# A change to a kernel

A Trainium2 kernel in Tile. Each change is traced through the code before it is run; then its result is given, and at the end why.

## The inputs

From the reference program:

~~~python
kernel_name = 'mk_adj_resnorm_d4_adj_64_10cda7'
~~~

The reference program's inputs, by name, type and shape:

~~~text
x: float32 [4096, 64]
adj: float32 [4096, 4096]
L0_gnn_weight: float32 [4, 64, 64]
L1_gnn_W_gat: float32 [64, 64]
L1_gnn_a_gat: float32 [128, 1]
L1_gnn_w_ih_e: float32 [192, 128]
L1_gnn_w_hh_e: float32 [192, 64]
L1_gnn_b_ih_e: float32 [192]
L1_gnn_b_hh_e: float32 [192]
L1_gnn_w_ih_n: float32 [192, 64]
L1_gnn_w_hh_n: float32 [192, 64]
L1_gnn_b_ih_n: float32 [192]
L1_gnn_b_hh_n: float32 [192]
L2_gnn_weight: float32 [64, 64]
L2_gnn_bias: float32 [64]
L3_gnn_weight: float32 [64, 64]
L3_gnn_bias: float32 [64]
~~~

## The kernel

This version passes the check below. Parts that the changes do not touch are left out, as marked.

~~~python
import math
from contextlib import ExitStack
import concourse.bass as bass
import concourse.tile as tile
from concourse import mybir
from concourse.masks import make_identity
from concourse._compat import with_exitstack
F32 = mybir.dt.float32
F32R = mybir.dt.float32r
BF16 = mybir.dt.bfloat16
U16 = mybir.dt.uint16
MASK = mybir.dt.float8e4
# ... lines 13 to 15 left out
PSUM = bass.MemoryType.PSUM
# ... lines 17 to 41 left out
def gnn4_kernel(
# ... lines 43 to 46 left out
    w_cheb: bass.AP,
    w_gat: bass.AP,
    a_gat: bass.AP,
# ... lines 50 to 57 left out
    w_dec: bass.AP,
    b_dec: bass.AP,
    w_hyp: bass.AP,
    b_hyp: bass.AP,
    out: bass.AP,
):
    nc = tc.nc
    P = 128
    N, F = x.shape
    NB = N // P
    GB = 4
    GW = GB * P
    NG = NB // GB
    CB = 4
    NCH = NB // CB
    H3 = 3 * F
    const = ctx.enter_context(tc.tile_pool(name="const", bufs=1))
    keep = ctx.enter_context(tc.tile_pool(name="keep", bufs=1))
    sm = ctx.enter_context(tc.tile_pool(name="sm", bufs=2))
    dram = ctx.enter_context(tc.tile_pool(name="dram", bufs=1, space=DRAM))
    def gcols(g):
        return slice(g * GW, (g + 1) * GW)
    staying = ctx.enter_context(ExitStack())
    staying_p = staying.enter_context(tc.tile_pool(name="staying", bufs=2, side="right"))
    front = ctx.enter_context(ExitStack())
    front_p = front.enter_context(tc.tile_pool(name="front", bufs=1, side="right"))
    going = ctx.enter_context(ExitStack())
    going_p = going.enter_context(tc.tile_pool(name="going", bufs=2))
    five = (going_p, going_p, staying_p, staying_p, front_p)
    places = []
    def row_tile(name):
        places.append(name)
        return five[(len(places) - 1) % 5].tile([P, GB, CB * P], F32, name=name, tag="raw")
    def load_raw(g, c):
        raw = row_tile("raw")
# ... lines 93 to 101 stand in the diff
    nc.vector.tensor_copy(identb, ident)
    not_ident = const.tile([P, P], F32, name="not_ident")
    nc.vector.tensor_scalar(not_ident, ident, -1.0, 1.0, ALU.mult, ALU.add)
    neg_inf = const.tile([P, 1], F32, name="neg_inf")
    nc.vector.memset(neg_inf, NEG_INF)
    one_col = const.tile([P, 1], F32, name="one_col")
    nc.vector.memset(one_col, 1.0)
    pair = const.tile([P, F], F32, name="pair")
    nc.vector.tensor_tensor(pair, ident[:, 0:F], ident[:, F:P], ALU.add)
    HP = P // 2
    QG = 4
    follow = const.tile([P, HP], BF16, name="follow")
    with tc.tile_pool(name="tri", bufs=1) as tri_p:
        tri = tri_p.tile([P, P], F32, name="tri")
        nc.vector.memset(tri, 1.0)
        nc.gpsimd.affine_select(
            out=tri, in_=tri, pattern=[[-1, P]], compare_op=ALU.is_gt, fill=0.0, base=0, channel_multiplier=1
        )
        lower, upper = slice(0, HP), slice(HP, P)
        nc.vector.scalar_tensor_tensor(
            follow[lower, :], ident[lower, lower], -float(MAX_NEIGH), tri[lower, lower], ALU.mult, ALU.add
        )
        nc.vector.tensor_scalar(tri[upper, :], tri[upper, :], -1.0, 1.0, ALU.mult, ALU.add)
        nc.vector.scalar_tensor_tensor(
            follow[upper, :], ident[upper, upper], float(MAX_NEIGH), tri[upper, upper], ALU.mult, ALU.add
        )
    nat_a = keep.tile([P, NB, F], F32, name="nat_a")
    tr_a = keep.tile([P, N], F32, name="tr_a")
    tr_x = tr_a[:, 0 : N // 2].rearrange("p (m n) -> p m n", n=P)
    def parts_tile(name):
        return keep.tile([P, NB, 2 * F], F32, name=name, tag="parts")
    before = parts_tile("before").rearrange("p b f -> p (b f)").rearrange("p (q k i) -> p q k i", q=2, k=CB)
    now = {}
    diag = keep.tile([P, NB], F32, name="diag")
    deg = keep.tile([P, NB], F32, name="deg")
    n2 = keep.tile([P, NB], F32, name="n2")
    no_negative = keep.tile([1, 1], mybir.dt.int32, name="no_negative")
# ... lines 139 to 169 stand in the diff
        nc.gpsimd.memset(t[:, :, F - 1], 1.0)
        nc.scalar.copy(t[:, :, 0 : F - 1], nat_a[:, gblocks(g), 0 : F - 1])
    def turn_pairs(pool, g):
        t = ones_in[g]
        ps = pool.tile([P, GB // 2, P], F32, name="post", tag="post")
        for m in range(GB // 2):
            in_order(nc.tensor.transpose(ps[:, m, :], t[:, 2 * m : 2 * m + 2, :].rearrange("p b f -> p (b f)"), ident))
        nc.scalar.copy(tr_x[:, g * GB // 2 : (g + 1) * GB // 2, :], ps)
    def split(g, src, w, sp_hi, sp_mid, sp_lo):
        gs, src = gblocks(g), src[:, :, 0:w]
        rest = sm.tile([P, GB, F], F32, name="sp_rest", tag="t0")[:, :, 0:w]
        nc.vector.tensor_copy(sp_hi[:, gs, 0:w], src)
        nc.vector.tensor_tensor(rest, src, sp_hi[:, gs, 0:w], ALU.subtract)
        nc.vector.tensor_copy(sp_mid[:, gs, 0:w], rest)
        nc.vector.tensor_tensor(rest, rest, sp_mid[:, gs, 0:w], ALU.subtract)
        nc.vector.tensor_copy(sp_lo[:, gs, 0:w], rest)
    def split_two(src, two):
        w = src.shape[2]
        high, rest = two[:, :, 0:w], two[:, :, F : F + w]
        nc.vector.tensor_copy(high.bitcast(F32R), src)
        nc.vector.tensor_tensor(rest.bitcast(F32R), src, high, ALU.subtract)
    def over_rows(t, n=F):
        return t.unsqueeze(2).to_broadcast([P, GB, n])
    def layernorm(dst, y, by_ln=False, by_scale=False):
# ... lines 194 to 212 left out
        if by_scale:
            nc.vector.scalar_tensor_tensor(s, mv[:, :, 0], -1.0, r, ALU.mult, ALU.mult)
            for b in range(GB):
                nc.scalar.activation(dst[:, b, :], y[:, b, :], AF.Identity, bias=s[:, b : b + 1], scale=r[:, b : b + 1])
            return
        nc.vector.tensor_tensor(dst, y, over_rows(mv[:, :, 0]), ALU.subtract)
        nc.vector.tensor_tensor(dst, dst, over_rows(r), ALU.mult)
    def layernorm_steps(dst, y, by_ln):
# ... lines 221 to 235 left out
        def normed():
            r = sm.tile([P, GB], F32, name="ln_r")
            nc.vector.reciprocal(r, s)
            nc.vector.tensor_tensor(r, ve, r, ALU.mult)
            nc.vector.tensor_tensor(s, s, r, ALU.add)
            nc.vector.reciprocal(r, s)
            nc.vector.tensor_scalar_mul(r, r, 2.0)
            nc.vector.tensor_tensor(dst, y, over_rows(mv[:, :, 0]), ALU.subtract)
            nc.vector.tensor_tensor(dst, dst, over_rows(r), ALU.mult)
        return spread_of, root, normed
    def centre(g):
        gs = gblocks(g)
        mean = sm.tile([P, GB], F32, name="mean")
        nc.vector.tensor_reduce(mean, nat_a[:, gs, 0:F], AX.X, ALU.add)
        nc.vector.tensor_scalar_mul(mean, mean, -1.0 / F)
        nc.vector.tensor_tensor(nat_a[:, gs, 0:F], nat_a[:, gs, 0:F], over_rows(mean), ALU.add)
    wg = const.tile([F, F], F32, name="wg")
    wd = const.tile([P, F], F32, name="wd")
    wh = const.tile([F, F], F32, name="wh")
# ... lines 255 to 271 stand in the diff
    whh_e = const.tile([P, GC + 4], F32, name="whh_e")
    whh_n = const.tile([P, GC], F32, name="whh_n")
    wq_signed = const.tile([P, 2, H3], F32, name="wq_signed")
    def attention_weights(wp, wps):
        HQ = H3 // 2
        raws = {
            name: wp.tile([HQ, 2, F], F32, name=f"raw_{name}") for name in ("ihp", "ihm", "ihn", "hhe", "hhn")
        }
        rows = {name: wp.tile([F + 1, H3], F32, name=f"row_{name}") for name in ("hhe", "hhn")}
        states = {name: wp.tile([P, GC + 4], F32, name=f"state_{name}") for name in ("hhe", "hhn")}
        twice = wp.tile([P, P], F32, name="twice")
        acol = wp.tile([F, 2], F32, name="acol")
        wih_n = wp.tile([F, H3], F32, name="wih_n")
# ... lines 285 to 299 stand in the diff
            lambda: [load_raw_weights("ihn", w_ih_n, 0), load_raw_weights("hhe", w_hh_e, 0)],
            lambda: [load_raw_weights("hhn", w_hh_n, 0), load_rest()],
            lambda: load_biases("hhe", b_ih_e, b_hh_e),
            lambda: load_biases("hhn", b_ih_n, b_hh_n),
        ]
        def turned(name):
            ps = wps.tile([F, H3], F32, name=f"turned_{name}", tag="post")
            for t in range(2):
                in_order(nc.tensor.transpose(ps[:, t * HQ : (t + 1) * HQ], raws[name][:, t, :], ident[0:HQ, 0:HQ]))
            return ps
        def leave_out(w):
            in_order(nc.vector.tensor_scalar(w[:, 0 : F - 1], w[:, 0 : F - 1], w[:, F - 1 : F], None, ALU.subtract))
            in_order(nc.vector.memset(w[:, F - 1 : F], 0.0))
        def first_input(name, dst):
            ps = turned(name)
            for q in range(2):
                nc.scalar.copy(dst[q * F : (q + 1) * F, 0:H3], ps)
        def second_input():
            nc.scalar.copy(wih_n, turned("ihn"))
        def both_halves():
            nc.gpsimd.memset(twice, 0.0)
            for q in range(2):
                nc.vector.tensor_copy(twice[0:F, q * F : (q + 1) * F], ident[0:F, 0:F])
                nc.vector.memset(twice[F : F + 1, (q + 1) * F - 1 : (q + 1) * F], 1.0)
        def leave(name):
            for t in range(2):
                leave_out(raws[name][:, t, :])
        def state_turned(name):
            ps, dst = turned(name), states[name]
            in_order(nc.scalar.copy(dst[0:F, F:H3], ps[:, 0 : 2 * F]))
            in_order(nc.scalar.copy(dst[0:F, 0:F], ps[:, 2 * F : H3]))
        def state(name, to):
            dst = states[name]
            row = rows[name][F : F + 1, :]
            in_order(nc.vector.tensor_tensor(dst[F : F + 1, F:H3], dst[F : F + 1, F:H3], row[:, 0 : 2 * F], ALU.add))
            in_order(nc.vector.tensor_copy(dst[F : F + 1, 0:F], row[:, 2 * F : H3]))
            in_order(nc.vector.tensor_scalar_mul(dst[:, 0:F], dst[:, 0:F], 0.5))
        def state_twice(name, to):
            w, dst = to.shape[1], states[name]
            ps = wps.tile([P, w], F32, name=f"state_ps_{name}", tag="post")
            in_order(nc.tensor.matmul(ps, lhsT=twice, rhs=dst[:, 0:w], start=True, stop=True))
            in_order(nc.scalar.copy(to, ps))
        def turned_gat():
            ps = wps.tile([F, F], F32, name="wgt_ps", tag="post")
            in_order(nc.tensor.transpose(ps, wg, ident[0:F, 0:F]))
            nc.scalar.copy(wgt, ps)
        def gat_and_cell():
            ps = wps.tile([F, H3], F32, name="wq_ps", tag="post")
            in_order(nc.tensor.matmul(ps, lhsT=wgt, rhs=wih_n, start=True, stop=True))
            for q in range(2):
                nc.scalar.copy(wq_signed[q * F : (q + 1) * F, q, :], ps)
            leave_out(wgt)
        def score_weights():
            ps = wps.tile([F, 2], F32, name="wa_ps", tag="post")
            in_order(nc.tensor.matmul(ps, lhsT=wgt, rhs=acol, start=True, stop=True))
# ... lines 355 to 359 left out
            for q in range(2):
                half = slice(q * F, (q + 1) * F)
                nc.vector.tensor_copy(wih_pp[half, H3 : H3 + 2], wa_two[:, 0, :])
                nc.vector.tensor_copy(wih_mm[half, H3 : H3 + 2], wa_two[:, 1, :])
            nc.vector.tensor_copy(wih_pp[0:F, H3 + 2 : H3 + 3], ident[0:F, F - 1 : F])
            nc.vector.tensor_copy(wih_mm[0:F, H3 + 3 : H3 + 4], ident[0:F, F - 1 : F])
        return loads, [
# ... lines 367 to 373 left out
        at = pool.tile([P, CB, GW], F32, name="at1", tag=tag)
        nc.sync.dma_start(at, adj_t[g][:, c * CB : (c + 1) * CB, :])
        return at
    def keep_mask(queue, mask, g, c):
        queue.dma_start(mask_t[g][:, c * CB : (c + 1) * CB, :].bitcast(F32), mask.bitcast(F32))
# ... lines 379 to 381 left out
    third_rows = sum(([NG - 1 - i, i] for i in range(NG // 2)), [])
    last_row = third_rows[-1]
    def normed_third(g, t_h, ps_p):
        gs = gblocks(g)
        o = ps_p.tile([P, GB, P], F32, name="post", tag="post")
        for b in range(GB):
            nc.tensor.transpose(o[:, b, :], t_h[:, cols(b)], ident)
        y = sm.tile([P, GB, F], F32, name="y0", tag="y")
        nc.vector.tensor_tensor(y, o[:, :, 0:F], nat_a[:, gs, :], ALU.add)
        nc.vector.tensor_tensor(y, o[:, :, F:P], y, ALU.add)
        layernorm(nat_a[:, gs, 0:F], y)
        centre(g)
        split_two(nat_a[:, gs, 0 : F - 1], now["parts"][:, gs, :])
    with tc.tile_pool(name="acc", bufs=1) as acc_p, tc.tile_pool(
        name="cols0", bufs=4
    ) as cols_p, tc.tile_pool(name="kept0", bufs=1) as kept_p, tc.tile_pool(name="diag0", bufs=2) as diag_p, tc.tile_pool(
        name="ps_t0", bufs=3, space=PSUM
    ) as ps_t, tc.tile_pool(name="ps_a0", bufs=1, space=PSUM) as ps_a, tc.tile_pool(
        name="ps_p0", bufs=2, space=PSUM
    ) as ps_p:
# ... lines 402 to 419 stand in the diff
        def halves(ps, k, rhs, jb, first, last):
            q = jb % 2
            in_order(nc.tensor.matmul(
                ps[q * F : (q + 1) * F, :], lhsT=cheb_n[:, jb, k, :], rhs=rhs,
                start=first, stop=last, skip_group_check=True,
            ))
        def both(ps, k, rhs, jb, first, last):
            in_order(nc.tensor.matmul(ps, lhsT=cheb_n[:, jb, k : k + 2, :], rhs=rhs, start=first, stop=last))
        def out_of(ps, name):
            t = acc_p.tile([P, GW], F32, name=name, tag=name if name == "t_h" else "tcol", bufs=2)
            nc.scalar.copy(t, ps)
            return t
        def new_post(w=F):
            return ps_p.tile([P, GB, w], F32, name="post", tag="post")
        def twice_into(to, t, g):
            if g > NG // 2:
                o = new_post(P)
                for b in range(GB):
                    in_order(nc.tensor.transpose(o[:, b, :], t[:, cols(b)], ident))
                ways = (o[:, :, 0:F], o[:, :, F:P])
            else:
                o = new_post()
                for b in range(GB):
                    in_order(nc.tensor.matmul(o[:, b, :], lhsT=t[:, cols(b)], rhs=pair, start=True, stop=True))
# ... lines 444 to 446 left out
        dpart = acc_p.tile([P, NG, NCH, GB], F32, name="dpart")
        lows = acc_p.tile([P, NG * NCH], F32, name="lows")
# ... lines 449 to 451 left out
        def after_first(g, t_h, w_ps, diag_at):
            gs = gblocks(g)
            d_ps = ps_a.tile([P, GW], F32, name="d_ps")
            t_d = acc_p.tile([P, GW], F32, name="t_d", tag="tcol", bufs=2)
            if g:
                in_order(nc.vector.tensor_tensor(t_h[0:F, :], w_ps[0:F, :], t_h[0:F, :], ALU.add))
                nc.scalar.copy(t_w[g % 2][F:P, :], w_ps[F:P, :])
            def first():
                twice_into(cheb_n[:, gs, 1, :], t_h, g)
            def on_diagonal():
                for k in range(CB):
                    halves(d_ps, 1, diag_at[:, k, :], g * GB + k, k < 2, k >= 2)
                if g:
                    in_order(nc.vector.tensor_tensor(t_d, d_ps, t_w[g % 2], ALU.add))
                else:
                    nc.scalar.copy(t_d, d_ps)
            def second():
                twice_into(cheb_n[:, gs, 2, :], t_d, g)
            def taken_off():
                nc.gpsimd.tensor_tensor(nat_a[:, gs, :], nat_a[:, gs, :], cheb_n[:, gs, 1, :], ALU.subtract)
            return [first, on_diagonal, second, taken_off]
# ... lines 473 to 480 stand in the diff
                aside[n].insert(1, lambda g=NG - 2 - n: turned_x(g))
# ... lines 482 to 487 stand in the diff
        for g in range(NG):
            h_ps = ps_a.tile([P, GW], F32, name="h_ps")
            w_ps = ps_a.tile([P, GW], F32, name="w_ps") if g else None
            row = {}
            for c in reversed(range(NCH)):
                raw = first_raw.pop() if first_raw else load_raw(g, c)
                if g == NG - 1 and 4 <= c < g:
                    at = kept_p.tile([P, CB, GW], F32, name="at", tag="at") if c == g - 1 else before[:, c - 4]
                else:
                    at = (diag_p if c == g else cols_p).tile([P, CB, GW], F32, name="at", tag="at")
                for k in range(CB):
                    jb = c * CB + k
                    tp = ps_t.tile([P, GW], F32, name="tp", tag="tp")
                    for b in range(GB):
                        in_order(nc.tensor.transpose(tp[:, cols(b)], raw[:, b, cols(k)], ident))
                        if g * GB + b == jb:
                            scrap = sm.tile([P, P], F32, name="scrap")
                            in_order(nc.vector.scalar_tensor_tensor(
                                scrap, raw[:, b, cols(k)], 1.0, ident, ALU.mult, ALU.mult,
                                accum_out=diag[:, jb : jb + 1],
                            ))
                    nc.scalar.copy(at[:, k, :], tp)
# ... lines 510 to 513 left out
                def tile_before(h_ps=h_ps, w_ps=w_ps, c=c, at=at, g=g, row=row):
                    for k in range(CB):
# ... lines 516 to 518 left out
                        else:
                            halves(h_ps, 0, at[:, k, :], jb, c == NCH - 1 and k < 2, c == g and k >= CB - 2)
# ... lines 521 to 525 left out
                if aside:
                    for work in aside.pop(0):
# ... lines 528 to 530 left out
                n = g * NCH + c
                in_order(nc.vector.tensor_reduce(lows[:, n : n + 1], raw.rearrange("p b j -> p (b j)"), AX.X, ALU.min))
                if g == NG - 1 or (g == NG - 2 and c == g):
# ... lines 534 to 543 left out
        low_ps = ps_p.tile([1, 1], F32, name="low_ps", tag="post")
# ... lines 545 to 549 left out
            at = free.tile([P, CB, GW], F32, name="at", tag="at" if free in (cols_p, kept_p) else "raw") if free else row_tile("at")
            nc.sync.dma_start(at, adj_t[g][:, c * CB : (c + 1) * CB, :])
            return at
        def after_second(g, ps):
            gs = gblocks(g)
            t_v = out_of(ps, "t_v")
            o = new_post(P)
            for b in range(GB):
                nc.tensor.transpose(o[:, b, :], t_v[:, cols(b)], ident)
            to = cheb_n[:, gs, 2, :]
            nc.vector.scalar_tensor_tensor(to, o[:, :, 0:F], 2.0, to, ALU.mult, ALU.add)
            nc.vector.tensor_tensor(nat_a[:, gs, :], o[:, :, F:P], nat_a[:, gs, :], ALU.add)
        held = {}
        def third_sums(g, ps):
            if g == last_row:
                nc.scalar.copy(sum_last, ps)
# ... lines 566 to 576 left out
        for g in reversed(range(NG - 1)):
            ps = ps_a.tile([P, GW], F32, name="pass2", tag=("h_ps", "w_ps")[g % 2])
            for c in reversed(range(g + 1, NCH)):
                at = load0(g, c)
                for k in range(CB):
                    both(ps, 1, at[:, k, :], c * CB + k, c == NCH - 1 and k == 0, c == g + 1 and k == CB - 1)
# ... lines 583 to 588 left out
        for g in range(NG):
            nc.vector.tensor_reduce(
                deg[:, gblocks(g)], dpart[:, g, :, :].rearrange("p c b -> p b c"), AX.X, ALU.add
# ... lines 592 to 594 left out
        for m, g in enumerate(third_rows):
            ps = ps_a.tile([P, GW], F32, name="pass3", tag=("h_ps", "w_ps")[m % 2])
            row = list(reversed(range(g + 1)))
# ... lines 598 to 616 left out
        with_at = [load1(pool, NG - 1, c, "raw") for c, pool in enumerate((staying_p, staying_p, front_p))]
# ... lines 618 to 622 left out
    tr_c = tr_x
    nat_b = tr_a[:, N // 2 : N].rearrange("p (b f) -> p b f", b=NB)
    middle = ctx.enter_context(ExitStack())
    late = middle.enter_context(tc.tile_pool(name="late", bufs=1))
    sup_two, over_two = [late.tile([P, NB, 2 * F], BF16, name=name) for name in ("sup_two", "over_two")]
    sup_lo, over_lo = [late.tile([P, NB, F], BF16, name=name) for name in ("sup_lo", "over_lo")]
    turns_of = [list(range(NG - QG, NG)), list(range(NG - QG))]
    def load2(to, groups, c):
        bs = slice(c * CB, (c + 1) * CB)
        further = slice(c * CB + 1, (c + 1) * CB + 1)
        for q, g in enumerate(groups):
            nc.sync.dma_start(to[q][0:HP, :, :], mask_t[g][HP:P, bs, :])
            nc.sync.dma_start(to[q][HP:P, :, :], mask_t[g][0:HP, further, :])
        for q, g in enumerate(groups):
            nc.sync.dma_start(to[QG + q], mask_t[g][:, bs, :])
# ... lines 638 to 645 left out
        for at in with_at[:2] for n in range(QG)
# ... lines 647 to 649 left out
    def group_end(g, Q, nb, tl, sums, a_t, wq, by_ln=False):
# ... lines 651 to 659 left out
        xg = nat_a[:, gblocks(g), 0:F]
        got = {}
        def blocks(h):
            return [slice(b, b + nb) for b in range(2 * h, 2 * h + 2, nb)]
        def new(ps_p):
            return ps_p.tile([P, nb, GW], F32, name="post", tag="post")
        def gates(ps_p, h, whh, w, pairs):
            for bs in blocks(h):
                got[bs.start] = ps = new(ps_p)
                for i in range(nb):
                    b = bs.start + i
                    half = slice(b % 2 * F, b % 2 * F + F)
                    in_order(nc.tensor.matmul(
                        ps[:, i, 0:w], lhsT=tr_x[half, (g * GB + b) // 2, :], rhs=whh[half, :],
                        start=True, stop=(not pairs)
                    ))
                for i in range(nb):
                    b = bs.start + i
                    for m, (t, wt) in enumerate(pairs):
                        in_order(nc.tensor.matmul(
                            ps[:, i, F:w], lhsT=t[:, cols(b)], rhs=wt, start=False, stop=(m == len(pairs) - 1)
                        ))
        def edge_gates(ps_p, h):
            gates(ps_p, h, whh_e, GC + 4, sums)
        def edge_tanh(ps_p, h):
            for bs in blocks(h):
                nc.scalar.activation(rz[:, bs, :], got[bs.start][:, :, F:H3], AF.Tanh, scale=0.5)
        def edge_rest(ps_p, h):
            for bs in blocks(h):
                ps = got.pop(bs.start)
                nc.vector.tensor_copy(e[:, bs, :], ps[:, :, GC : GC + 4])
                nc.vector.scalar_tensor_tensor(n[:, bs, :], rz[:, bs, 0:F], 1.0, ps[:, :, 0:F], ALU.add, ALU.mult)
                nc.vector.tensor_tensor(n[:, bs, :], n[:, bs, :], ps[:, :, H3:GC], ALU.add)
        def node_gates(ps_p, h):
            gates(ps_p, h, whh_n, GC, ())
        def node_sum(ps_p, h):
            for bs in blocks(h):
                nc.vector.tensor_tensor(gin[:, bs, :], gin[:, bs, :], got[bs.start][:, :, F:GC], ALU.add)
        def node_tanh(ps_p, h):
            hs = slice(2 * h, 2 * h + 2)
            nc.scalar.activation(rz[:, hs, :], gin[:, hs, 0 : 2 * F], AF.Tanh, scale=0.5)
        def node_rest(ps_p, h):
            for bs in blocks(h):
                ps = got.pop(bs.start)
                nc.vector.scalar_tensor_tensor(n[:, bs, :], rz[:, bs, 0:F], 1.0, ps[:, :, 0:F], ALU.add, ALU.mult)
            hs = slice(2 * h, 2 * h + 2)
# ... lines 706 to 708 left out
        def new_state(dst):
            nc.vector.tensor_tensor(dst, xg, n, ALU.subtract)
            nc.vector.scalar_tensor_tensor(dst, rz[:, :, F : 2 * F], 1.0, dst, ALU.add, ALU.mult)
            nc.vector.scalar_tensor_tensor(dst, dst, 0.5, n, ALU.mult, ALU.add)
        def scores(ps_p):
# ... lines 714 to 718 left out
            nc.vector.tensor_scalar(has, has, 1.0, -NEG_INF, ALU.subtract, ALU.mult)
# ... lines 720 to 726 left out
            for q in range(Q):
                nc.vector.tensor_tensor(s[:, :, q], s[:, :, q], top, ALU.subtract)
# ... lines 729 to 748 left out
        def gathered(ps_p, h):
            for bs in blocks(h):
                got[bs.start] = ps = new(ps_p)
                for i in range(nb):
                    in_order(nc.tensor.matmul(
                        ps[:, i, 0 : Q * H3], lhsT=a_t[:, cols(bs.start + i)], rhs=wq[:, 0:Q, :], start=True, stop=True
                    ))
        def shared(ps_p, h):
            for bs in blocks(h):
                ps = got.pop(bs.start)
                for i in range(nb):
                    b = bs.start + i
# ... lines 761 to 767 left out
        def summed(ps_p):
            got["y"] = y = sm.tile([P, GB, F], F32, name="y1", tag="y")
            nc.vector.tensor_tensor(edge, edge, node, ALU.add)
            for b in range(GB):
                jb = g * GB + b
                nc.vector.scalar_tensor_tensor(
                    y[:, b, :], edge[:, b, :], diag[:, jb : jb + 1], nat_a[:, jb, 0:F], ALU.mult, ALU.add
                )
        def normed(part):
            def step(ps_p):
                if part == 0:
                    got["norm"] = layernorm_steps(nat_b[:, gblocks(g), :], got["y"], by_ln)
# ... lines 780 to 782 left out
        def decay_parts(ps_p):
            split(g, nat_b[:, gblocks(g), :], F, sup_two[:, :, 0:F], sup_two[:, :, F : 2 * F], sup_lo)
            nc.vector.tensor_tensor(
                nat_b[:, gblocks(g), :], nat_b[:, gblocks(g), :], bd.unsqueeze(1).to_broadcast([P, GB, F]), ALU.add
            )
        def decay_copies(ps_p):
            for there, here in ((over_two, sup_two), (over_lo, sup_lo)):
                for q in range(2):
                    nc.gpsimd.dma_start(
                        there[(1 - q) * HP : (2 - q) * HP, gblocks(g), :], here[q * HP : (q + 1) * HP, gblocks(g), :]
# ... lines 793 to 816 left out
    def attention(signed, cols_p, sg, tl, ps_a, ps_p):
# ... lines 818 to 820 left out
        there = {n: at for n, at in enumerate(with_at)}
        def load(n):
# ... lines 823 to 838 left out
        def masks(n):
            g, c = order[n]
            load(n)
            at = there[n]
            if c == g:
                whole_mask(n)
                for k in range(CB):
                    in_order(nc.vector.tensor_tensor(at[:, k, cols(k)], at[:, k, cols(k)], not_ident, ALU.mult))
# ... lines 847 to 862 left out
        def wide(ps, two, c):
            for k in range(CB):
                jb = c * CB + k
                for q in range(Q):
                    in_order(nc.tensor.matmul(
                        ps[q], lhsT=parts[:, jb, :].bitcast(F32R), rhs=two[q][:, k, :].bitcast(F32R),
                        start=(jb == 0), stop=(jb == NB - 1),
                    ))
        def weighed(ps, of, c):
            for k in range(CB):
                for q in range(2) if signed else (k % 2,):
                    in_order(nc.tensor.matmul(
                        ps[q * F : (q + 1) * F, :], lhsT=nat_a[:, c * CB + k, 0:F],
                        rhs=of[q if signed else 0][:, k, :],
                        start=(c == 0 and k < 3 - Q), stop=(c == NCH - 1 and k >= CB - 3 + Q), skip_group_check=True,
# ... lines 878 to 884 left out
        order = [(g, c) for g in reversed(range(NG)) for c in range(NCH)]
        lead = 0 if signed else 2
        if not signed:
            for n in range(5):
                load(n)
        ahead = [masks(n) for n in range(lead)]
        steps = [nothing, nothing, lambda ps_p: put_ones(last_row), lambda ps_p: turn_pairs(ps_p, last_row)]
        for n, (g, c) in enumerate(order):
            if n == 0:
                normed_third(last_row, sum_last, ps_p)
            if not signed:
                load(n + 4)
                if n + 5 < len(order) - 3:
                    load(n + 5)
# ... lines 899 to 903 left out
            two, of = ahead.pop(0)
            work = [
                lambda: wide(wide_ps, two, c),
                lambda: weighed(a_ps, of, c),
            ]
            if c % 2 and c < NCH - 1:
# ... lines 910 to 916 left out
            if (g, c) == (0, 4):
                load2(first_masks, turns_of[0], NCH - 1)
            if c == NCH - 1:
                w_t = [tl.tile([P, GW], F32, name=f"p_t{q}") for q in range(Q)] if g else last_p
                a_t = tl.tile([P, GW], F32, name="a_t") if g else last_a
                nc.scalar.copy(w_t[0], wide_ps[0])
                if signed:
                    nc.vector.tensor_copy(w_t[1], wide_ps[1])
                nc.scalar.copy(a_t, a_ps)
# ... lines 926 to 930 left out
    for signed in (False, True):
        with cmp.Else() if signed else tc.If(all_positive > 0) as block:
            cmp = block
            with tc.tile_pool(name="cols1", bufs=3 if not signed else 2) as cols_p, tc.tile_pool(name="sign1", bufs=1) as sg, tc.tile_pool(
                name="tail1", bufs=1
            ) as tl, tc.tile_pool(name="ps_a1", bufs=1 if signed else 2, space=PSUM) as ps_a, tc.tile_pool(
# ... lines 937 to 941 left out
    nat_c = some[:, N // 2 : N].rearrange("p (b f) -> p b f", b=NB)
    tr_o = some[:, 0 : N // 4].bitcast(BF16).rearrange("p (m n) -> p m n", n=P)
    inside = const.tile([P, NB], F32, name="inside")
    rabs = const.tile([P, NB], F32, name="rabs")
    left = {}
    def prepare(two):
        bs = slice(two[0] * GB, (two[1] + 1) * GB)
        c, r = inside[:, bs], rabs[:, bs]
        nc.vector.tensor_scalar(c, n2[:, bs], -1.0, 1.0, ALU.mult, ALU.add)
# ... lines 951 to 953 left out
        nc.vector.tensor_tensor(
            nat_c[:, bs, 0 : F - 1], nat_a[:, bs, 0 : F - 1], r.unsqueeze(2).to_broadcast([P, 2 * GB, F - 1]), ALU.mult
        )
        nc.vector.scalar_tensor_tensor(nat_c[:, bs, F - 1], n2[:, bs], 1.0, r, ALU.add, ALU.mult)
        for g in two:
            left[g] = sides = sm.tile([P, GB, F], F32, name="sides", tag="o_sb")
            nc.gpsimd.memset(sides, 0.0)
            nc.vector.tensor_scalar(sides[:, :, 0], inside[:, gblocks(g)], 0.0, None, ALU.is_ge)
            nc.vector.tensor_scalar(sides[:, :, 1], inside[:, gblocks(g)], 0.0, None, ALU.is_lt)
    def turn_prepared(ps_p, g):
        ps = ps_p.tile([P, 2 * GB // 2, P], F32, name="post", tag="post")
        ms = slice(g * GB // 2, (g + 1) * GB // 2)
        for n, t in enumerate((nat_c[:, gblocks(g), :], left.pop(g))):
            for m in range(GB // 2):
                two = t[:, 2 * m : 2 * m + 2, :].rearrange("p b f -> p (b f)")
                nc.tensor.transpose(ps[:, n * GB // 2 + m, :], two, ident)
        nc.vector.tensor_copy(tr_c[:, ms, :], ps[:, 0 : GB // 2, :])
        nc.scalar.copy(tr_o[:, ms, :], ps[:, GB // 2 : GB, :])
    def constants3():
        to_right = const.tile([P, 2, P], F32, name="to_right", tag="whh_n")
        to_other = const.tile([P, 2, P], BF16, name="to_other", tag="wih_mm")
        spread = const.tile([P, F + 1], F32, name="spread", tag="whh_e")
        wh_x = const.tile([P, 2, F], F32, name="wh_x", tag="wih_pp")
        w = sm.tile([P, F], F32, name="w_right", tag="scrap")
        not_last = sm.tile([P, 1], F32, name="not_last", tag="low")
        nc.vector.tensor_scalar(not_last, pair[:, F - 1 : F], -1.0, 1.0, ALU.mult, ALU.add)
        nc.vector.tensor_scalar(w[:, 0 : F - 1], pair[:, 0 : F - 1], 1.0, -4.0 * SCALE, ALU.add, ALU.mult)
        nc.vector.tensor_scalar(w[:, 0 : F - 1], w[:, 0 : F - 1], not_last, None, ALU.mult)
        nc.vector.tensor_scalar_mul(w[:, F - 1 : F], pair[:, F - 1 : F], SCALE)
# ... lines 983 to 985 left out
        for q in range(2):
            half = slice(q * F, (q + 1) * F)
            two = slice(q * F, q * F + 2)
            for c in range(2):
                nc.vector.tensor_copy(to_right[half, q, c * F : (c + 1) * F], w[half, :])
                for n in range(2):
                    k = q * F + 1 - n
                    nc.vector.tensor_scalar_mul(
                        to_other[two, q, c * F + n : c * F + n + 1], ident[two, k : k + 1], OPPOSITE
                    )
        nc.vector.tensor_copy(spread[:, 0 : F - 1], pair[:, 0 : F - 1])
        nc.vector.tensor_scalar(spread[:, F - 1 : F], pair[:, F - 1 : F], -1.0, None, ALU.add)
        nc.vector.tensor_copy(spread[:, F : F + 1], pair[:, F - 1 : F])
        return to_right, to_other, spread, wh_x
    decayed = {}
    def ends(two):
        bs = slice(two[0] * GB, (two[1] + 1) * GB)
        x2 = nat_a[:, bs, 0:F]
# ... lines 1004 to 1008 left out
        def over_all(t):
            return t.unsqueeze(2).to_broadcast([P, 2 * GB, F])
        def summed(ps_p):
            o = ps_p.tile([P, GB, 2 * F], F32, name="post", tag="post")
            for b in range(GB):
                for q, g in enumerate(two):
                    nc.tensor.matmul(
                        o[:, b, q * F : (q + 1) * F], lhsT=decayed[g][:, cols(b)], rhs=wd, start=True, stop=True
                    )
            halves = "p (q b) f -> p q b f"
            nc.vector.tensor_tensor(
                x2.rearrange(halves, q=2), o.rearrange("p b (q f) -> p q b f", q=2),
                nat_b[:, bs, :].rearrange(halves, q=2), ALU.add,
# ... lines 1022 to 1030 left out
        def rest(ps_p):
# ... lines 1032 to 1036 left out
            nc.vector.tensor_tensor(x2, x2, over_all(mv[:, :, 0]), ALU.subtract)
            nc.vector.tensor_tensor(x2, x2, over_all(r), ALU.mult)
            nc.vector.scalar_tensor_tensor(s, mv[:, :, 1], float(F), r, ALU.mult, ALU.mult)
            nc.vector.tensor_tensor(n2[:, bs], s, r, ALU.mult)
            nc.vector.tensor_reduce(ve, x2, AX.X, ALU.add)
            nc.vector.tensor_scalar_mul(ve, ve, 1.0 / F)
            nc.vector.tensor_tensor(x2, x2, over_all(ve), ALU.subtract)
        return [summed, roots, rest, lambda ps_p: prepare(two)] + [
            lambda ps_p, g=g: turn_prepared(ps_p, g) for g in two
        ]
    with tc.tile_pool(name="mask2", bufs=3) as mk_p, tc.tile_pool(name="wt2", bufs=3) as wt_p, tc.tile_pool(
        name="ps_c2", bufs=1, space=PSUM
    ) as ps_c, tc.tile_pool(name="ps_a2", bufs=1, space=PSUM) as ps_a, tc.tile_pool(
        name="ps_p2", bufs=2, space=PSUM
    ) as ps_p:
        def masks2():
            return [mk_p.tile([P, CB, GW], MASK, name=f"m{n}") for n in range(2 * QG)]
        def gather_two(jb, half, a, wt, acc):
            for r in range(2):
                rows = slice(r * HP, (r + 1) * HP)
                in_order(nc.tensor.matmul(
                    acc[2 * a + r], lhsT=(sup_two if r == half else over_two)[rows, jb, :],
                    rhs=wt[half][a][rows, :].bitcast(BF16),
                    start=(jb == NB - 1 and half == 1), stop=(jb == 0 and half == 0), skip_group_check=True,
                ))
        def gather_lo(jb, half, wt, acc):
            for q in range(QG):
                a, r = divmod(q, 2)
                rows = slice(r * HP, (r + 1) * HP)
                to = (a + r) % 2 * F
                in_order(nc.tensor.matmul(
                    acc[q][to : to + F, :], lhsT=(sup_lo if r == half else over_lo)[rows, jb, :],
                    rhs=wt[half][a][rows, :].bitcast(BF16), start=False, stop=False, skip_group_check=True,
# ... lines 1070 to 1073 left out
        for turn, groups in enumerate(turns_of):
# ... lines 1075 to 1078 left out
            if turn == 0:
                chunks = {NCH - 1: (first_masks[QG:], first_masks[:QG])}
                chunks[NCH - 2] = load2(masks2(), groups, NCH - 2)
            else:
                chunks = {NCH - 1: load2(masks2(), groups, NCH - 1)}
            for h in reversed(range(2 * NB)):
                jb, odd = divmod(h, 2)
                c, k = divmod(jb, CB)
                if odd:
                    wt = [[wt_p.tile([P, GW], U16, name=f"wt{half}{a}") for a in range(2)] for half in range(2)]
                    if k == CB - 2 and c > 0 and c - 1 not in chunks:
                        chunks[c - 1] = load2(masks2(), groups, c - 1)
                for a in range(2):
                    for r in range(2):
                        in_order(nc.tensor.matmul(
                            cnt[a][r * HP : (r + 1) * HP, :], lhsT=follow, rhs=chunks[c][odd][2 * a + r][:, k, :],
                            start=(h == 2 * NB - 1), stop=True, skip_group_check=True,
# ... lines 1096 to 1100 left out
                for work in [gathers.pop(0) for _ in range(min(len(gathers), 4 if odd else 2))]:
# ... lines 1102 to 1104 left out
                two = [
                    lambda half=half, a=a, jb=jb, wt=wt, acc=acc: gather_two(jb, half, a, wt, acc)
                    for half in (1, 0) for a in range(2)
                ]
                lo = [lambda half=half, jb=jb, wt=wt, acc=acc: gather_lo(jb, half, wt, acc) for half in (1, 0)]
                gathers += lo + two if jb == 0 else two + lo
                if jb == 0:
                    def copies(ps_p, acc=acc, groups=groups):
                        for q, g in enumerate(groups):
                            decayed[g] = three.tile([P, GW], F32, name=f"sums{q}")
# ... lines 1115 to 1127 left out
    with tc.tile_pool(name="o3", bufs=1) as op, tc.tile_pool(name="cols3", bufs=3) as cols_p, tc.tile_pool(
        name="w3", bufs=4
    ) as wp3, tc.tile_pool(name="el3", bufs=3) as el, tc.tile_pool(name="f3", bufs=2) as fp, tc.tile_pool(
        name="r3", bufs=2
    ) as rp, tc.tile_pool(name="ps_v3", bufs=2, space=PSUM) as ps_v, tc.tile_pool(
        name="ps_a3", bufs=2, space=PSUM
    ) as ps_a, tc.tile_pool(name="ps_p3", bufs=2, space=PSUM) as ps_p:
# ... lines 1135 to 1137 left out
        kappa = op.tile([P, 2, NB], F32, name="kappa")
        rvs = [op.tile([P, GW], F32, name=f"rv{q}") for q in range(2)]
        ros = [op.tile([P, GW], BF16, name=f"ro{q}") for q in range(2)]
        def right(i):
            q = seq.index(i) % 2
            for to, w, t in ((rvs[q], to_right, tr_c), (ros[q], to_other, tr_o)):
                ps = ps_p.tile([P, GW], F32, name="post", tag="post")
                for b in range(GB):
                    nc.tensor.matmul(
                        ps[:, cols(b)], lhsT=w[:, b % 2, :], rhs=t[:, (i * GB + b) // 2, :], start=True, stop=True
                    )
                nc.scalar.copy(to, ps)
            return rvs[q], ros[q]
        seq = turns_of[0] + turns_of[1]
        tiles = [(i, j) for n, i in enumerate(seq) for j in seq[n:]]
        NT = len(tiles)
        own, mirrored = {}, {}
        nc.gpsimd.memset(tb[F:P, gcols(seq[0])], 0.0)
        for g in seq[1:]:
            nc.vector.memset(tb[0:F, gcols(g)], 0.0)
# ... lines 1158 to 1167 left out
        def columns(n):
            i, j = tiles[n // 2]
            return slice(2 * P if i == j and n % 2 else 0, GW)
        rights, sums, fs = {}, {}, {}
        vs, ws, rts = {}, {}, {}
        NU = 2 * NT
        def product(n):
# ... lines 1175 to 1179 left out
            for k in range(HB):
                jb = j * CB + (n % 2) * HB + k
                half = slice(jb % 2 * F, jb % 2 * F + F)
                in_order(nc.tensor.matmul(
                    vs[n][:, k, cs], lhsT=tr_c[half, jb // 2, :], rhs=rights[i][0][half, cs], start=True, stop=True
# ... lines 1185 to 1191 left out
        def opposite(n):
# ... lines 1193 to 1196 left out
            for k in range(HB):
                jb = j * CB + (n % 2) * HB + k
                half = slice(jb % 2 * F, jb % 2 * F + F)
                in_order(nc.tensor.matmul(
                    vs[n][:, k, cs], lhsT=tr_o[half, jb // 2, :], rhs=rights[i][1][half, cs],
# ... lines 1202 to 1207 left out
        def turn(n):
# ... lines 1209 to 1211 left out
            if i == j:
                tp = ps_p.tile([P, GW], F32, name="post", tag="post")
                for k in range(HB):
                    for b in range(HB):
                        nc.tensor.transpose(tp[:, cols(HB * k + b)], fs[t][:, b, cols(HB + k)], ident)
# ... lines 1217 to 1219 left out
            for b in (HB * h, HB * h + 1):
                tp = ps_p.tile([P, GW], F32, name="post", tag="post")
                for k in range(CB):
                    nc.tensor.transpose(tp[:, cols(k)], fs[t][:, k, cols(b)], ident)
# ... lines 1224 to 1226 left out
        def gather(t, h, tm):
            if t is not None:
                i, j = tiles[t]
                if i == j and h == 0:
                    sums[i] = ps_a.tile([P, GW], F32, name="sums_ps")
                bank = sums[i]
            else:
                bank = sums[seq[-1]]
            for k in (HB * h, HB * h + 1):
# ... lines 1236 to 1240 left out
                if tm is not None:
                    above, below = tiles[tm]
                    if k == 0 and above != seq[0]:
                        in_order(nc.tensor.matmul(
                            bank[F:P, :], lhsT=ident[:, F:P], rhs=tb[:, gcols(below)],
# ... lines 1246 to 1252 left out
            if tm is not None and h:
                to = tb[F:P, gcols(tiles[tm][1])]
                work.append(lambda: nc.scalar.copy(to, bank[F:P, :]))
            if t is not None and h and tiles[t][1] == seq[-1]:
                g = tiles[t][0]
                work.append(lambda: nc.scalar.copy(tb[0:F, gcols(g)], bank[0:F, :]))
                seam.extend(finals(g))
            return work
        def factors(ps_p):
            t = sm.tile([P, NB], F32, name="plus")
# ... lines 1263 to 1270 left out
        def weights(ps_p):
            ps = ps_p.tile([P, GW], F32, name="post", tag="post")
# ... lines 1273 to 1275 left out
            ps = ps_p.tile([P, GW], F32, name="post", tag="post")
            nc.tensor.matmul(ps[:, 0:F], lhsT=t, rhs=wh, start=True, stop=True)
            nc.vector.tensor_copy(spread_w, ps[:, 0:F])
            for q in range(2):
                half = slice(q * F, (q + 1) * F)
# ... lines 1281 to 1288 left out
                ps = ps_p.tile([P, GB, F + 1], F32, name="post", tag="post")
# ... lines 1290 to 1297 left out
                o = ps_p.tile([P, GB, 2, F], F32, name="post", tag="post")
# ... lines 1299 to 1345 left out
        while n < NU + 2 or turns or gathers:
# ... lines 1347 to 1361 left out
            if n >= 2 and n - 2 < NU:
# ... lines 1363 to 1372 left out
                before = t - 1 if t and tiles[t - 1][0] != tiles[t - 1][1] else None
# ... lines 1374 to 1400 left out
        before, last = seam[:-6], seam[-5:]
# ... lines 1402 to 1445 left out
~~~

## The check

Each version is built for the chip and then run in the instruction-level simulator with its race detector on. The run must end, and the outputs must be finite and agree with the reference within bounds. A version can fail by a data race, a semaphore race, a deadlock, NaN or inf, wrong values, a read of memory that it has not written, or a refusal by the build. The simulator fills memory that was never written with NaN and refuses most reads of bytes that still belong to an earlier tile. Tile gives a tile its slot at its first write; tiles of one tag take their slots in the order in which the code first writes them, while other ready work may be reordered; a deadlock over slots is found when the kernel is built.

## Change 1, to the kernel above

~~~diff
--- before.py
+++ after.py
@@ -93,9 +93,6 @@
         nc.sync.dma_start(raw, adj[gcols(g), c * CB * P : (c + 1) * CB * P].rearrange("(b p) j -> p b j", p=P))
         return raw
     first_raw = [load_raw(0, NCH - 1)]
-    w_poly = const.tile([F, 4, F], F32, name="w_poly")
-    for k in reversed(range(4)):
-        nc.sync.dma_start(w_poly[:, 3 - k, :], w_cheb[k, :, :])
     ident = const.tile([P, P], F32, name="ident")
     make_identity(nc, ident)
     identb = const.tile([P, P], BF16, name="identb")
@@ -139,31 +136,28 @@
     adj_t = [dram.tile([P, NB, GW], F32, name=f"adj_t{g}") for g in range(NG)]
     mask_t = [dram.tile([P, NB + 1, GW], MASK, name=f"mask_t{g}") for g in range(NG)]
     none_t = const.tile([HP, GW], MASK, name="none_t")
-    for g in reversed(range(NG)):
-        nc.scalar.dma_start(
+    cheb, w_poly = [before[:, q, 0, 0 : 4 * F].rearrange("p (k f) -> p k f", k=4) for q in range(2)]
+    def load_x(queue, g):
+        return queue.dma_start(
             nat_a[:, g * GB : (g + 1) * GB, :], x[g * GW : (g + 1) * GW, :].rearrange("(b p) f -> p b f", p=P)
         )
+    for g in reversed(range(NG // 2, NG)):
+        load_x(nc.scalar, g)
+    for q in range(2):
+        nc.gpsimd.dma_start(cheb[q * F : (q + 1) * F, :, :], w_cheb.rearrange("k i o -> i k o"))
+    for g in reversed(range(NG // 2)):
+        load_x(nc.gpsimd, g)
     def constant_fills():
         nc.gpsimd.memset(none_t, 0.0)
     def masks_behind():
         for g in range(NG):
-            nc.gpsimd.dma_start(mask_t[g][0:HP, NB, :], none_t)
+            in_order(nc.gpsimd.dma_start(mask_t[g][0:HP, NB, :], none_t))
     def in_order(ins):
         return tc.keep_in_program_order(ins)
     def cols(b):
         return slice(b * P, (b + 1) * P)
     def gblocks(g):
         return slice(g * GB, (g + 1) * GB)
-    def to_columns(pool, dst, src, w, copy):
-        ps = pool.tile([P, GW], F32, name="post", tag="post")
-        for b in range(GB):
-            in_order(nc.tensor.transpose(ps[0:w, cols(b)], src[:, b, :], ident))
-        copy(dst, ps[0:w, :])
-    def to_rows(pool, src, w):
-        ps = pool.tile([P, GB, w], F32, name="post", tag="post")
-        for b in range(GB):
-            nc.tensor.transpose(ps[:, b, :], src[:, cols(b)], ident[0:w, 0:w])
-        return ps
     ones_in = {}
     def put_ones(g):
         ones_in[g] = t = sm.tile([P, GB, F], F32, name="with_ones")
@@ -255,17 +249,19 @@
     bd = const.tile([P, F], F32, name="bd")
     bh = const.tile([P, F], F32, name="bh")
     def poly_weights():
-        in_order(nc.vector.tensor_tensor(w_poly[:, 2, :], w_poly[:, 2, :], w_poly[:, 0, :], ALU.subtract))
-        in_order(nc.vector.tensor_tensor(w_poly[:, 3, :], w_poly[:, 3, :], ident[0:F, 0:F], ALU.add))
+        in_order(nc.vector.tensor_copy(w_poly[:, 0, :], cheb[:, 3, :]))
+        in_order(nc.vector.tensor_copy(w_poly[:, 1, :], cheb[:, 2, :]))
+        in_order(nc.vector.tensor_tensor(w_poly[:, 2, :], cheb[:, 1, :], cheb[:, 3, :], ALU.subtract))
+        in_order(nc.vector.tensor_tensor(w_poly[:, 3, :], cheb[:, 0, :], pair, ALU.add))
     def load_decay():
         for q in range(2):
-            nc.sync.dma_start(wd[q * F : (q + 1) * F, :], w_dec)
-        nc.sync.dma_start(bd, b_dec.partition_broadcast(P))
+            in_order(nc.gpsimd.dma_start(wd[q * F : (q + 1) * F, :], w_dec))
+        in_order(nc.gpsimd.dma_start(bd, b_dec.partition_broadcast(P)))
     def decay_weights():
         in_order(nc.vector.tensor_scalar_mul(wd, wd, 2.0**DECAY_SHIFT))
     def load_hyp():
-        nc.sync.dma_start(wh, w_hyp)
-        nc.sync.dma_start(bh, b_hyp.partition_broadcast(P))
+        in_order(nc.gpsimd.dma_start(wh, w_hyp))
+        in_order(nc.gpsimd.dma_start(bh, b_hyp.partition_broadcast(P)))
     GC = 4 * F
     wih_pp = const.tile([P, H3 + 4], F32, name="wih_pp")
     wih_mm = const.tile([P, H3 + 4], F32, name="wih_mm")
@@ -285,15 +281,15 @@
         wgt = wp.tile([F, F], F32, name="wgt")
         wa_two = wp.tile([F, 2, 2], F32, name="wa_two")
         def load_raw_weights(name, src, c0):
-            nc.sync.dma_start(raws[name], src[:, c0 : c0 + F].rearrange("(t p) f -> p t f", p=HQ))
+            in_order(nc.gpsimd.dma_start(raws[name], src[:, c0 : c0 + F].rearrange("(t p) f -> p t f", p=HQ)))
         def load_biases(name, b_ih, b_hh):
             dst = states[name]
             nc.gpsimd.memset(dst, 0.0)
-            nc.sync.dma_start(dst[F : F + 1, F:GC], b_ih.unsqueeze(0))
-            nc.sync.dma_start(rows[name][F : F + 1, :], b_hh.unsqueeze(0))
+            in_order(nc.gpsimd.dma_start(dst[F : F + 1, F:GC], b_ih.unsqueeze(0)))
+            in_order(nc.gpsimd.dma_start(rows[name][F : F + 1, :], b_hh.unsqueeze(0)))
         def load_rest():
-            nc.sync.dma_start(wg, w_gat)
-            nc.sync.dma_start(acol, a_gat.rearrange("(t k) o -> k (t o)", t=2))
+            in_order(nc.gpsimd.dma_start(wg, w_gat))
+            in_order(nc.gpsimd.dma_start(acol, a_gat.rearrange("(t k) o -> k (t o)", t=2)))
             nc.gpsimd.memset(wq_signed, 0.0)
         loads = [
             lambda: [load_raw_weights("ihp", w_ih_e, 0), load_raw_weights("ihm", w_ih_e, F)],
@@ -402,18 +398,26 @@
         cheb_n = acc_p.tile([P, NB, 3, F], F32, name="cheb_n")
         t_w = [acc_p.tile([P, GW], F32, name=f"t_w{q}") for q in range(2)]
         def turned_x(g):
-            to_columns(ps_p, tr_a[0:F, gcols(g)], nat_a[:, gblocks(g), :], F, nc.scalar.copy)
+            ps = ps_p.tile([P, GB // 2, P], F32, name="post", tag="post")
+            for m in range(GB // 2):
+                two = nat_a[:, g * GB + 2 * m : g * GB + 2 * m + 2, :].rearrange("p b f -> p (b f)")
+                in_order(nc.tensor.transpose(ps[:, m, :], two, ident))
+            in_order(nc.scalar.copy(tr_x[:, g * GB // 2 : (g + 1) * GB // 2, :], ps))
         def x_products(g):
-            for h in range(2):
-                o = ps_p.tile([P, GB // 2, 4 * F], F32, name="post", tag="post")
-                bs = slice(g * GB + 2 * h, g * GB + 2 * h + 2)
-                for b in range(2):
+            os = [ps_p.tile([P, GB // 2, 4 * F], F32, name="post", tag="post") for b in range(2)]
+            for m in range(GB // 2):
+                for b, o in enumerate(os):
+                    half = slice(b * F, (b + 1) * F)
                     in_order(nc.tensor.matmul(
-                        o[:, b, :], lhsT=tr_a[0:F, cols(g * GB + 2 * h + b)],
-                        rhs=w_poly.rearrange("p k f -> p (k f)"), start=True, stop=True
+                        o[:, m, :], lhsT=tr_x[half, g * GB // 2 + m, :],
+                        rhs=w_poly[half, :, :].rearrange("p k f -> p (k f)"), start=True, stop=True
                     ))
-                in_order(nc.scalar.copy(cheb_n[:, bs, :, :].rearrange("p b k f -> p b (k f)"), o[:, :, 0 : 3 * F]))
-                in_order(nc.scalar.copy(nat_a[:, bs, :], o[:, :, 3 * F : 4 * F]))
+            ms = slice(g * GB // 2, (g + 1) * GB // 2)
+            terms = cheb_n.rearrange("p (m b) k f -> p b m (k f)", b=2)
+            sums = nat_a.rearrange("p (m b) f -> p b m f", b=2)
+            for b, o in enumerate(os):
+                in_order(nc.scalar.copy(terms[:, b, ms, :], o[:, :, 0 : 3 * F]))
+                in_order(nc.scalar.copy(sums[:, b, ms, :], o[:, :, 3 * F : 4 * F]))
         def zero_halves():
             for t in t_w:
                 nc.gpsimd.memset(t, 0.0)
@@ -473,8 +477,7 @@
         win = ExitStack()
         win_p = win.enter_context(tc.tile_pool(name="win", bufs=1, side="right"))
         loads, weight_steps = attention_weights(win_p, ps_p)
-        aside = [[constant_fills], [load_decay, zero_halves], [load_hyp]]
-        aside += [[load] for load in loads] + [[masks_behind], [decay_weights]]
+        aside = [[constant_fills], [zero_halves], []] + [[load] for load in loads] + [[load_decay], [load_hyp]]
         for n in range(NG):
             aside[n].insert(0, lambda g=NG - 1 - n: x_products(g))
             if n + 1 < NG:
@@ -482,6 +485,7 @@
         while weight_steps:
             row, c = divmod(len(aside), NCH)
             aside.append([weight_steps.pop(0)] if c and NCH - 1 - c > row else [])
+        aside += [[] for _ in range(3 * NCH - len(aside))] + [[masks_behind], [decay_weights]]
         turned_x(NG - 1)
         poly_weights()
         tile_before = None
~~~

### Trace

1. Hunks in order.
- H1: const tile `w_poly` [F,4,F] and its four sync DMAs removed.
- H2: `cheb`, `w_poly` become views of `before[:, 0, 0, 0:4F]` and `before[:, 1, 0, 0:4F]`. x loads split: upper groups on scalar, lower on gpsimd. `w_cheb` loaded twice into `cheb`. `masks_behind` DMAs in order. `to_columns`, `to_rows` removed.
- H3: `poly_weights` builds `w_poly` from `cheb` on 128 partitions; decay and hyp loads move to gpsimd.
- H4: attention weight loads move to gpsimd.
- H5: `turned_x` writes `tr_x` by block pairs; `x_products` uses two "post" tiles, partition halves, strided copies.
- H6, H7: `aside` reordered; `masks_behind`, `decay_weights` placed after padding.

2. Sizes. `pair = ident[:, 0:F] + ident[:, F:P]` gives F = 64. `turns_of` with QG = 4 and `4 <= c < g` fit NG = 8, so NB = 32, N = 4096, NCH = 8, GW = 512. `before` is 32 x 128 = 4096 floats a partition, viewed as q=2, k=4, i=512. `cheb` is floats 0..255, `w_poly` floats 2048..2303. They are disjoint, each 4F = 256 floats.

3. Does `before` get overwritten while the weights are needed? `at = ... before[:, c - 4]` applies for g = 7 with c in 4..6, c = 6 going to `kept_p`; so c = 5 writes q=1 and c = 4 writes q=0, at tiles 58 and 59 of 64. `x_products` sits in `aside[0..7]`, popped during row g = 0. The last read of `w_poly` comes fifty tiles earlier, and both accesses are to one tile, so Tile orders the later scalar write behind the matmul reads.

4. Slot of tag "parts", bufs=1. `before` was first written at g = 7; now its first write is the `cheb` DMA at the start. It is the first tile of the tag in the printed code. The next `parts_tile` is created in left-out lines; its readers `split_two(..., now["parts"])` come in `normed_third`. Taking the slot earlier lengthens the life of `before` backwards only, and the release point is unchanged. No cycle shows.

5. The `cheb` load: destination `cheb[q*64:(q+1)*64, :, :]` is [64,4,64]; source "k i o -> i k o" is [64,4,64], last dim contiguous 256 bytes, 256 runs. Both halves are written, so all 128 partitions hold Wk at index k. Same dtype, gpsimd may issue it.

6. `poly_weights`. Old: `w_poly[:, 3-k] = w_cheb[k]`, so slots were W3, W2, W1, W0; then slot 2 -= slot 0 (W1 − W3) and slot 3 += I. New: slot 0 = `cheb[:,3]` = W3, slot 1 = W2, slot 2 = W1 − W3, slot 3 = W0 + `pair`. `pair[p, f]` is 1 at f = p for p < 64 and at f = p − 64 above, so each half receives I. Both inputs start at partition 0. All four slots are written before `x_products(7)`, since `poly_weights()` precedes the main loop.

7. `turned_x(g)`. PSUM [128,2,128] fp32 is 1 KiB, within a bank. Input: blocks 4g+2m, 4g+2m+1 as [128,128], contiguous in `nat_a`. Output partitions 0..63 are features of the even block, 64..127 of the odd one. `tr_x` index 2g..2g+1: g = 7 writes 14,15 (columns 1792..2047 of `tr_a`), g = 0 writes 0,1. All within N//2.

8. Order of reads of `nat_a`. `turned_x(7)` runs first; `aside[n]` holds `x_products(7-n)` then `turned_x(6-n)`. `turned_x(g)` reads raw x one entry before `x_products(g)` overwrites those blocks. The x load for g is emitted at setup for all g: `range(4,8)` reversed on scalar, `range(4)` reversed on gpsimd, covering 0..7.

9. `x_products(g)`. Each `o` is [128,2,256] fp32 = 2 KiB, one bank; two live at once in "post" with bufs=2. Trip m=0: b=0 writes os[0][:,0], b=1 writes os[1][:,0]. The first slot waits for the tile two back, the second for the previous one; in the printed steps those are released by their scalar copies, already emitted. For n = 0: `turned_x(7)` ps, os[0], os[1], then `turned_x(6)` ps waits on the copies of os[0]. Could a post tile from left-out work be held across? Lines 521 to 525 and 528 to 530 are left out; the printed users release in the same function, and two-live use fits two slots.

10. Row tiles. `lhsT=tr_x[half]` and `rhs=w_poly[half]` both start at partition 0 or 64, K = 64. The Trainium skill, PSUM — Partial Sum Buffer, warns that two row tiles writing one bank × quadrant collide. Row tile 0 writes only os[0], row tile 64 only os[1], two separate live tiles and therefore two banks. The two `start=True` writes in one bank clear bits only; nothing accumulates, so m=0 data stays.

11. Copies out. `terms[p, b, m]` is block 2m+b; `ms` = 2g..2g+1. `o_b[:, j]` came from `tr_x[half b, 2g+j]`, block 4g+2j+b = 2(2g+j)+b. For g = 3, b = 1, j = 1: block 15, `terms[:,1,7]` = block 15. Shapes [128,2,192] and [128,2,64] match. Steps stay inside the row. Every block of `cheb_n` and `nat_a` is written once.

12. Removed write: `tr_a[0:64, 0:4096]`. Does anyone read it unwritten now? `tr_x` is rewritten by `turn_pairs`; `nat_b` (columns 2048..4095, all 128 partitions) could not have relied on a write to 64 partitions and is written by `layernorm_steps`. `to_columns` had `turned_x` as its printed user; `to_rows` has no printed caller. Left-out lines cannot be checked.

13. `aside` count. `loads` has 5 entries (ihp/ihm, ihn/hhe, hhn/rest, two biases). Old length 3+5+2 = 10; new 3+5+2 = 10. Weight steps start at the same index and loads keep indices 3..7. `zero_halves` stays at 1, before `t_w` is used for g ≥ 1. Padding to 24 uses a range evaluated before the extension; a negative count gives nothing. `masks_behind` lands at 24 or later, `decay_weights` next, after `load_decay` at 8. With 64 tiles popping one entry each, both are reached. `none_t` is set at entry 0. `mask_t[..., NB]` is read by `load2` in attention, `wd`, `wh`, `bh` later still.

14. Gpsimd DMAs. `memset(dst)` then DMA into `dst` are one tile, ordered by Tile. `acol` source "k (t o)" has 128 single-element runs, small; `partition_broadcast` repeats the source, allowed. The Trainium skill, SBUF — State Buffer, says a DVE 2-port instruction delays descriptor writing until it ends; that is a stall. SBUF use falls by 1 KiB.

15. Weighing. No fault is certain. The riskiest new access is the paired row-tile matmuls, closed by `os = [ps_p.tile(...) for b in range(2)]`, one bank per half. Next come the early slot of `before` and the added `in_order` chains, a possible build deadlock resting on unseen lines. The forecast is a pass.

Verdict before the run: it passes the check (chance of passing: 80 in 100).

### Result

The version passed the check. It also gave the right result on a Trainium2 chip.

## Why change 1 passed

A near version failed with a data race:

~~~text
PsumBankConflict: PSUM bank conflict (core 0): PE WRITE(post_225) and the earlier PE WRITE(post_225) both use PSUM bank 6, partitions 0-31, and nothing orders them: the earlier instruction is PE instruction #20 and engine PE is only synchronized with PE instructions through #6. PSUM collision: two Tensor Engine matmuls from different row tiles (stationary operands at SBUF partitions 64 and 0, tiling mode 64x128) write the same PSUM bank quadrant (partitions 0-127 and 0-127) without ordering. The PE array runs different row tiles of one tiling mode concurrently; on trn2 this is NRT error 1004 (PSUM_COLLISION) at 4 or more fp32 columns per matmul and silently wrong sums at 1-2 columns.
[cut]
~~~

From that version to this one:

~~~diff
--- before.py
+++ after.py
@@ -405,16 +405,18 @@
             in_order(nc.scalar.copy(tr_x[:, g * GB // 2 : (g + 1) * GB // 2, :], ps))
         def x_products(g):
-            os = [ps_p.tile([P, GB // 2, 4 * F], F32, name="post", tag="post") for m in range(GB // 2)]
-            for n in range(2):
-                for b in range(2):
-                    m, half = (n + b) % 2, slice(b * F, (b + 1) * F)
+            os = [ps_p.tile([P, GB // 2, 4 * F], F32, name="post", tag="post") for b in range(2)]
+            for m in range(GB // 2):
+                for b, o in enumerate(os):
+                    half = slice(b * F, (b + 1) * F)
                     in_order(nc.tensor.matmul(
-                        os[m][:, b, :], lhsT=tr_x[half, g * GB // 2 + m, :],
+                        o[:, m, :], lhsT=tr_x[half, g * GB // 2 + m, :],
                         rhs=w_poly[half, :, :].rearrange("p k f -> p (k f)"), start=True, stop=True
                     ))
-            for m, o in enumerate(os):
-                bs = slice(g * GB + 2 * m, g * GB + 2 * m + 2)
-                in_order(nc.scalar.copy(cheb_n[:, bs, :, :].rearrange("p b k f -> p b (k f)"), o[:, :, 0 : 3 * F]))
-                in_order(nc.scalar.copy(nat_a[:, bs, :], o[:, :, 3 * F : 4 * F]))
+            ms = slice(g * GB // 2, (g + 1) * GB // 2)
+            terms = cheb_n.rearrange("p (m b) k f -> p b m (k f)", b=2)
+            sums = nat_a.rearrange("p (m b) f -> p b m f", b=2)
+            for b, o in enumerate(os):
+                in_order(nc.scalar.copy(terms[:, b, ms, :], o[:, :, 0 : 3 * F]))
+                in_order(nc.scalar.copy(sums[:, b, ms, :], o[:, :, 3 * F : 4 * F]))
         def zero_halves():
             for t in t_w:
~~~

The riskiest place is `x_products`. Its matmuls take `lhsT=tr_x[half, g * GB // 2 + m, :]` with `half` starting at partition 0 or 64, so they are two row tiles with K = 64. The deciding rule is in the Trainium skill, PSUM — Partial Sum Buffer: writes from different row tiles must not reach one bank at the same time, and software has to keep them apart. The message states the same rule.

The near version picked the PSUM tile by the pair index, `os[m][:, b, :]` with `m, half = (n + b) % 2, ...`. The tile `os[0]` was written at n=0, b=0 from partition 0 and at n=1, b=1 from partition 64; `os[1]` got the two in the opposite order. Each tile is 2 x 256 fp32 = 2 KiB, one bank, so both row tiles wrote one bank. The message shows this: two writes to `post_225`, bank 6, stationary operands at partitions 64 and 0. It does not name the function, but `x_products` is the only code that differs between the two versions. `in_order` fixed only the queue order.

This version picks the tile by the half: `for b, o in enumerate(os)` with `o[:, m, :]`. Each bank receives one row tile, and the views `terms[:, b, ms, :]` and `sums[:, b, ms, :]` return the blocks to index 2m+b.

The trace in hindsight. The forecast was right. Step 10 decided it: each half writes its own `os[b]`, hence its own bank, which is the fault the near version shows. Step 4 calls `split_two(..., now["parts"])` a reader of the next `parts_tile`, but `split_two` also writes `high` and `rest` into that tile. The conclusion of the step still holds.

Steps 4, 9 and 12 rested on left-out lines; step 12 took `nat_b` to be written by `layernorm_steps` before any read, though the caller's middle lines are not printed. Step 2 inferred NG = 8 from `turns_of` and `4 <= c < g`. Step 13 assumed one `aside` entry popped per tile. The result settles the doubts over the early slot of `before`, the two live "post" tiles, the added `in_order` chains and the removed write to `tr_a`.

To carry over. When a change makes matmuls read operands from different partition halves, list for each PSUM tile the start partitions of the `lhsT` that write it, and check that no PSUM bank quadrant receives two row tiles of one tiling mode with nothing to order them. Program order on the tensor queue does not separate them.
